# A change to a kernel

A Trainium2 kernel in Tile for eight cores. Each change is traced through the code before it is run; then its result is given, and at the end why.

## The inputs

From the reference program:

~~~python
kernel_name = 'mk_conv_preact_d4_conv_nchw2048_r4_1588b6'
~~~

The reference program's inputs, by name, type and shape, before any split over the cores:

~~~text
x: bfloat16 [4, 512, 16, 32]
L0_conv_gate_w: bfloat16 [8, 512]
L0_conv_w1: bfloat16 [8, 1024, 512]
L0_conv_w2: bfloat16 [8, 512, 1024]
L0_conv_w3: bfloat16 [8, 1024, 512]
L1_conv_w3: bfloat16 [512, 1, 3]
L1_conv_w7: bfloat16 [512, 1, 7]
L1_conv_w15: bfloat16 [512, 1, 15]
L1_conv_w_mix: bfloat16 [32, 96]
L2_conv_w3: bfloat16 [512, 1, 3]
L2_conv_w7: bfloat16 [512, 1, 7]
L2_conv_w15: bfloat16 [512, 1, 15]
L2_conv_w_mix: bfloat16 [32, 96]
L3_conv_w3: bfloat16 [512, 1, 3]
L3_conv_w7: bfloat16 [512, 1, 7]
L3_conv_w15: bfloat16 [512, 1, 15]
L3_conv_w_mix: bfloat16 [32, 96]
~~~

## The kernel

This version passes the check below.

~~~python
import contextlib
import numpy as np
import concourse.bass as bass
from concourse import mybir
from concourse.libnrt import PhysicalAddress, get_dma_mask_from_physical, logical_to_physical_core_id
BF = mybir.dt.bfloat16
F32 = mybir.dt.float32
I32 = mybir.dt.int32
U32 = mybir.dt.uint32
ALU = mybir.AluOpType
ACT = mybir.ActivationFunctionType
AX = mybir.AxisListType
GROUPS = [list(range(8))]
NT = 2048
D = 512
F = 1024
W = 96
TL = 32
HP = TL + 8 * W
TAPS = (3, 7, 15)
JB = (2, 3, 5)
JU = (6, 10, 18)
J4 = (8, 12, 20)
NN = 76
NH = 12
NTOK = 304
def input_shard_spec():
    return {}
def _consts():
    p = np.arange(128)
    cb = np.zeros((128, 512), np.float32)
    cb[:, 0:128] = np.eye(128)
    cb[:, 128:256] = (p[:, None] > p[None, :])
    cb[:, 256:384] = 1.0
    cb[:, 384:512] = p[None, :]
    cf = np.zeros((128, 136), np.float32)
    cf[:, 0:128] = (p[:, None] // 16 == p[None, :] // 16) / 16.0
    cf[:, 128:136] = np.arange(8)[None]
    return cb, cf
def kernel(tc, ins, outs, dbg=None):
    nc = tc.nc
    V, S, PE, GP, SY = nc.vector, nc.scalar, nc.tensor, nc.gpsimd, nc.sync
    xin = ins["x"][:, :, :, :].rearrange("b t h d -> (b t) (h d)")
    cbn, cfn = _consts()
    import ml_dtypes
    btab = nc.inline_tensor(cbn.astype(ml_dtypes.bfloat16), name="btab")
    ftab = nc.inline_tensor(cfn, name="ftab")
    hm = np.ones((8, 128, NN), np.float32)
    hm[0::2, :, 0:NH] = 0.0
    htab = nc.inline_tensor(hm.reshape(8, 128 * NN), name="htab")
    with contextlib.ExitStack() as es:
        cp = es.enter_context(tc.sbuf_pool(name="cp", bufs=1))
        wk = es.enter_context(tc.sbuf_pool(name="wk", bufs=2))
        ps = es.enter_context(tc.psum_pool(name="ps", bufs=2))
        pid_s = SY.partition_id()
        ET = mybir.EngineType
        es.enter_context(tc.manual_schedule(engines={ET.PE, ET.Activation, ET.DVE, ET.Pool, ET.SP}))
        def evac(eng, out, in_):
            (S.copy if eng == "S" else V.tensor_copy)(out=out, in_=in_)
        x_own = cp.tile([128, 3, D], BF, name="x_own")
        SY.dma_start(x_own[:, 1:3, :], xin[bass.ds(pid_s * 256, 256), :].rearrange("(b p) d -> p b d", p=128))
        perm = cp.tile([128, 128], BF, name="perm")
        cb = cp.tile([128, 512], BF, name="cb")
        S.dma_start(cb[:], btab[:, :])
        cf = cp.tile([128, 136], F32, name="cf")
        S.dma_start(cf[:], ftab[:, :])
        gate = cp.tile([8, D], BF, name="gate")
        SY.dma_start(gate[:], ins["L0_conv_gate_w"][:, :])
        ident, tri, ones, iot = (cb[:, 128 * i:128 * i + 128] for i in range(4))
        gsum = cf[:, 0:128]
        iota8 = cf[:, 128:136]
        junk = cp.tile([128, 512], BF, name="junk", tag="Sel")
        V.memset(junk[:], 0.0)
        mhalf = cp.tile([128, 4], F32, name="mhalf")
        V.memset(mhalf[:], -0.5)
        onesn = cp.tile([128, 128], BF, name="onesn")
        GP.memset(onesn[:], 1.0 / 8192.0)
        epst = cp.tile([128, 1], F32, name="epst")
        GP.memset(epst[:], 1e-5)
        actw = wk.tile([128, 1], F32, name="actw")
        S.activation(out=actw[:], in_=mhalf[:, 0:1], func=ACT.Silu)
        w1r = cp.tile([128, 8, D], BF, name="w1r", tag="rawA")
        w32r = cp.tile([128, 2, 4096], BF, name="w32r", tag="rawBC")
        w3r = w32r[:, 0].rearrange("p (b d) -> p b d", b=8)
        w2r = w32r[:, 1].rearrange("p (b f) -> p b f", b=4)
        SY.dma_start(w1r[:], ins["L0_conv_w1"][bass.ds(pid_s, 1), :, :].rearrange("o (b p) d -> p (o b) d", p=128))
        SY.dma_start(w3r, ins["L0_conv_w3"][bass.ds(pid_s, 1), :, :].rearrange("o (b p) d -> p (o b) d", p=128))
        SY.dma_start(x_own[:, 0, :], xin[bass.ds((pid_s * 256 + (NT - 128)) % NT, 128), :])
        wmix = cp.tile([32, 3, 96], BF, name="wmix")
        traw = cp.tile([128, 3, 100], BF, name="traw")
        ROFF = (0, 12, 40)
        SOFF = (0, 24, 64)
        for l in range(3):
            SY.dma_start(wmix[:, l, :], ins[f"L{l+1}_conv_w_mix"][:, :])
            for s, k in enumerate(TAPS):
                SY.dma_start(traw[:, l, ROFF[s]:ROFF[s] + 4 * k].rearrange("p (h k) -> p h k", k=k), ins[f"L{l+1}_conv_w{k}"][:, :, :].rearrange("(h p) o k -> p h (o k)", p=128))
        SY.dma_start(w2r, ins["L0_conv_w2"][bass.ds(pid_s, 1), :, :].rearrange("o (b p) f -> p (o b) f", p=128))
        hmask = cp.tile([128, NN], F32, name="hmask")
        SY.dma_start(hmask[:], htab[bass.ds(pid_s, 1), :].rearrange("o (p f) -> (o p) f", p=128))
        RP = cp.tile([128, 4, 3, 136], BF, name="RP")
        GP.memset(RP[:], 0.0)
        Ts = {}
        TAGS = {(1, 0): "w3T", (1, 1): "w2T", (2, 0): "xs0", (2, 1): "w1T", (2, 2): "rawBC"}
        def t_alloc(l, s):
            T = Ts[l, s] = cp.tile([128, 16, J4[s], 32], BF, name=f"T{l}{s}", tag=TAGS.get((l, s), f"T{l}{s}"))
            GP.memset(T[:, :, 0:2, :], 0.0)
        wup = ps.tile([128, 512], F32, name="wup", tag="Y")
        def warm(n, w=512):
            for _ in range(n):
                PE.matmul(wup[:, 0:w], lhsT=junk[:, 0:128], rhs=junk[:, 0:w], start=True, stop=True)
        for a in range(4):
            V.tensor_copy(out=perm[:, 32 * a:32 * a + 32], in_=cb[:, 32 * (3 - a):32 * (3 - a) + 32])
        warm(8)
        t_alloc(0, 2)
        t_alloc(0, 1)
        gT = cp.tile([128, 4, 8], BF, name="gT")
        sg = cp.tile([128, 8], F32, name="sg")
        mrn = cp.tile([128, 3, 3], F32, name="mrn")
        Mk = cp.tile([128, 3, 8], BF, name="Mk")
        Wg = cp.tile([128, 3, 8], F32, name="Wg")
        def gating(bs, first):
            n = len(bs)
            sl_ = slice(bs[0], bs[0] + n)
            def t(name, shape, dt=F32):
                return wk.tile([128, n] + shape, dt, name=f"{name}{n}", bufs=1)
            if first:
                gtp = ps.tile([128, 4, 8], BF, name="gtp", tag="sm")
                for c in range(4):
                    PE.transpose(gtp[:, c, :], gate[:, 128 * c:128 * c + 128], ident[0:8, 0:8])
            xtp = ps.tile([128, 8, 128], BF, name="xtp", tag="Y")
            for i, b in enumerate(bs):
                for c in range(4):
                    PE.transpose(xtp[:, i * 4 + c, :], x_own[:, b, 128 * c:128 * c + 128], ident)
            if first:
                S.copy(out=gT[:], in_=gtp[:])
                warm(3)
            xT = wk.tile([128, 8, 128], BF, name="xT", bufs=1)
            S.copy(out=xT[:, 0:4 * n, :], in_=xtp[:, 0:4 * n, :])
            st6 = t("st6", [6])
            mv = t("mv", [2])
            for i, b in enumerate(bs):
                V.bn_stats(out=st6[:, i, :], in_=x_own[:, b, :])
                V.bn_aggr(out=mv[:, i, :], in_=st6[:, i, :])
            me = t("me", [2])
            V.tensor_copy(out=me[:, :, 0], in_=mv[:, :, 0])
            V.tensor_tensor(out=me[:, :, 1], in0=mv[:, :, 0], in1=mv[:, :, 0], op=ALU.mult)
            V.tensor_tensor(out=me[:, :, 1], in0=me[:, :, 1], in1=mv[:, :, 1], op=ALU.add)
            yield
            gps = ps.tile([128, 2 * n], F32, name="gps", tag="sm")
            PE.matmul(gps[:], lhsT=gsum, rhs=me[:].rearrange("p b k -> p (b k)"), start=True, stop=True)
            gm = t("gm", [2])
            V.tensor_copy(out=gm[:].rearrange("p b k -> p (b k)"), in_=gps[:])
            var = t("var", [])
            V.tensor_tensor(out=var[:], in0=gm[:, :, 0], in1=gm[:, :, 0], op=ALU.mult)
            V.tensor_scalar(out=mrn[:, sl_, 0], in0=gm[:, :, 0], scalar1=-1.0, scalar2=None, op0=ALU.mult)
            V.scalar_tensor_tensor(out=var[:], in0=gm[:, :, 1], scalar=1e-5, in1=var[:], op0=ALU.add, op1=ALU.subtract)
            GP.tensor_tensor(out=mrn[:, sl_, 1], in0=var[:], in1=mhalf[:, 0:n], op=ALU.pow)
            lg = ps.tile([128, 3, 8], F32, name="lg", tag="sm")
            if first:
                for c in range(4):
                    PE.matmul(lg[:, 2, :], lhsT=ones, rhs=gT[:, c, :], start=(c == 0), stop=(c == 3))
                V.tensor_copy(out=sg[:], in_=lg[:, 2, :])
            for i in range(n):
                for c in range(4):
                    PE.matmul(lg[:, i, :], lhsT=xT[:, i * 4 + c, :], rhs=gT[:, c, :], start=(c == 0), stop=(c == 3))
            m8 = t("m8", [8])
            ix = t("ix", [8], U32)
            lc = t("lc", [8])
            for i, b in enumerate(bs):
                V.scalar_tensor_tensor(out=lc[:, i, :], in0=sg[:], scalar=mrn[:, b, 0:1], in1=lg[:, i, :], op0=ALU.mult, op1=ALU.add)
            for i, b in enumerate(bs):
                V.max(out=m8[:, i, :], in_=lc[:, i, :])
            for i, b in enumerate(bs):
                V.max_index(out=ix[:, i, :], in_max=m8[:, i, :], in_values=lc[:, i, :])
            yield
            ixf = t("ixf", [2])
            V.tensor_copy(out=ixf[:], in_=ix[:, :, 0:2])
            tk = t("tk", [2, 8])
            V.tensor_tensor(out=tk[:], in0=iota8.unsqueeze(1).unsqueeze(1).broadcast_to([128, n, 2, 8]), in1=ixf[:].unsqueeze(3).broadcast_to([128, n, 2, 8]), op=ALU.is_equal)
            V.tensor_tensor(out=Mk[:, sl_, :], in0=tk[:, :, 0, :], in1=tk[:, :, 1, :], op=ALU.add)
            yield
            V.tensor_tensor(out=mrn[:, sl_, 2], in0=mrn[:, sl_, 0], in1=mrn[:, sl_, 1], op=ALU.mult)
            yield
            dd = t("dd", [])
            V.tensor_tensor(out=dd[:], in0=m8[:, :, 0], in1=m8[:, :, 1], op=ALU.subtract)
            V.tensor_tensor(out=dd[:], in0=dd[:], in1=mrn[:, sl_, 1], op=ALU.mult)
            th = t("th", [])
            S.activation(out=th[:], in_=dd[:], func=ACT.Tanh, scale=0.5)
            yield
            gw = t("gw", [2])
            for k in range(2):
                V.tensor_scalar(out=gw[:, :, k], in0=th[:], scalar1=0.5 - k, scalar2=0.5, op0=ALU.mult, op1=ALU.add)
            V.tensor_tensor(out=tk[:], in0=tk[:], in1=gw[:].unsqueeze(3).broadcast_to([128, n, 2, 8]), op=ALU.mult)
            V.tensor_tensor(out=Wg[:, sl_, :], in0=tk[:, :, 0, :], in1=tk[:, :, 1, :], op=ALU.add)
            yield
        w1T = cp.tile([128, 4, F], BF, name="w1T", tag="w1T")
        w3T = cp.tile([128, 4, F], BF, name="w3T", tag="w3T")
        w2T = cp.tile([128, 8, D], BF, name="w2T", tag="w2T")
        def wtile(wr, c2):
            tp = ps.tile([128, 2, 1024], BF, name="tpw", tag="A")
            for c in range(2):
                for fb in range(8):
                    PE.transpose(tp[:, c, 128 * fb:128 * fb + 128], wr[:, fb, 128 * (2 * c2 + c):128 * (2 * c2 + c) + 128], ident)
            return tp
        def wevac(wT, c2, c, tp, eng):
            evac(eng, wT[:, 2 * c2 + c, :], tp[:, c, :])
        def w2piece(i, eng):
            tp = ps.tile([128, 1024], BF, name="tpw2", tag="Y")
            for f in range(2):
                for db in range(4):
                    PE.transpose(tp[:, 512 * f + 128 * db:512 * f + 128 * db + 128], w2r[:, db, 128 * (2 * i + f):128 * (2 * i + f) + 128], ident)
            evac(eng, w2T[:, 2 * i:2 * i + 2, :].rearrange("p f d -> p (f d)"), tp[:])
        G0 = gating([1, 2], True)
        next(G0)
        next(G0)
        tpa = wtile(w1r[:], 0)
        wevac(w1T, 0, 0, tpa, "S")
        wevac(w1T, 0, 1, tpa, "S")
        next(G0)
        SC = ps.tile([128, 3, 8], F32, name="SC", tag="sm")
        PE.matmul(SC[:, 1:3, :], lhsT=tri, rhs=Mk[:, 1:3, :], start=True, stop=False, skip_group_check=True)
        PE.matmul(SC[:, 1, :], lhsT=ones, rhs=Mk[:, 2, :], start=False, stop=True, skip_group_check=True)
        tpb = wtile(w1r[:], 1)
        warm(2)
        sla = wk.tile([128, 2, 8], F32, name="sla", bufs=1)
        V.tensor_scalar(out=sla[:], in0=Mk[:, 1:3, :], scalar1=1000.0, scalar2=float(W - 1 - 1000), op0=ALU.mult, op1=ALU.add)
        next(G0)
        xn0 = cp.tile([128, 2, D], BF, name="xn0")
        def norm0(b):
            V.tensor_scalar(out=xn0[:, b, :], in0=x_own[:, 1 + b, :], scalar1=mrn[:, 1 + b, 1:2], scalar2=mrn[:, 1 + b, 2:3], op0=ALU.mult, op1=ALU.add)
        norm0(0)
        sl2 = wk.tile([128, 16, 2], BF, name="sl2", bufs=1)
        V.tensor_tensor(out=sl2[:], in0=sla[:].rearrange("p b e -> p (b e)").unsqueeze(2).broadcast_to([128, 16, 2]), in1=SC[:, 1:3, :].rearrange("p b e -> p (b e)").unsqueeze(2).broadcast_to([128, 16, 2]), op=ALU.subtract)
        P = cp.tile([128, 2, 8, W], BF, name="P", tag="P")
        for b in range(2):
            V.tensor_tensor(out=P[:, b].rearrange("p e (x y) -> p e x y", y=2),
                            in0=iot[:, 0:W].rearrange("p (x y) -> p x y", y=2).unsqueeze(1).broadcast_to([128, 8, W // 2, 2]),
                            in1=sl2[:, 8 * b:8 * b + 8, :].unsqueeze(2).broadcast_to([128, 8, W // 2, 2]), op=ALU.is_equal)
            if b == 0:
                norm0(1)
        xs = [cp.tile([128, 8, 2, W], BF, name=f"xs{z}", tag=f"xs{z}") for z in range(2)]
        xr = [cp.tile([128, 8, 2, W], BF, name=f"xr{z}", tag=f"xr{z}") for z in range(2)]
        with tc.collective(replica_groups=GROUPS, shared_outs=[xr[0][:], xr[1][:]], sems=2) as cc:
            incs = []
            for z in range(2):
                for ci in range(2):
                    c = 2 * z + ci
                    if ci:
                        dpa = ps.tile([128, 2, 512], F32, name="dpa", tag="A")
                    for eh in range(2):
                        if ci:
                            dpf = dpa[:, eh, 0:4 * W]
                        else:
                            dpf = ps.tile([128, 4 * W], F32, name="dp", tag="Y")[:]
                        for b in range(2):
                            PE.matmul(dpf, lhsT=xn0[:, b, 128 * c:128 * c + 128], rhs=P[:, b, 4 * eh:4 * eh + 4, :].rearrange("p e w -> p (e w)"), start=(b == 0), stop=(b == 1))
                        evac("SV"[eh], xs[z][:, 4 * eh:4 * eh + 4, ci, :], dpf.rearrange("p (e w) -> p e w", w=W))
                incs.append(cc.remote_dma_broadcast_einops(xr[z][:].rearrange("p s c w -> p s (c w)"), xs[z][:].rearrange("p s c w -> p s (c w)"), remote_sem=cc.sems[z], rearrange="R P S F -> S P R F"))
            for z in range(2):
                cc.wait_inc(cc.sems[z], incs[z], acquire=[xr[z][:]])
        for b in range(4):
            for s, K in enumerate(TAPS):
                GP.tensor_copy(out=RP[:, b, :, SOFF[s]:SOFF[s] + 4 * JU[s]].rearrange("p l (h u) -> p l h u", u=JU[s])[:, :, :, b:b + K],
                               in_=traw[:, :, ROFF[s]:ROFF[s] + 4 * K].rearrange("p l (h k) -> p l h k", k=K))
        wevac(w1T, 1, 0, tpb, "S")
        wevac(w1T, 1, 1, tpb, "V")
        for c2 in range(2):
            tpc = wtile(w3r, c2)
            wevac(w3T, c2, 0, tpc, "S")
            wevac(w3T, c2, 1, tpc, "V")
        G1 = gating([0], False)
        next(G1)
        wsel = cp.tile([128, 4, 408, 2], BF, name="wsel")
        def taps(h4):
            tp = ps.tile([128, 512], F32, name="tapp", tag="Y")
            for b in range(4):
                PE.matmul(tp[32 * b:32 * b + 32, 0:408], lhsT=ident[:, 32 * h4:32 * h4 + 32], rhs=RP[:, b].rearrange("p l n -> p (l n)"), start=True, stop=True, skip_group_check=True)
            S.copy(out=wsel[:, h4], in_=tp[:, 0:408].unsqueeze(2).broadcast_to([128, 408, 2]))
        wmT = cp.tile([128, 3, 3, 32], BF, name="wmT")
        mp = ps.tile([128, 9, 32], F32, name="mp", tag="sm")
        for i in range(9):
            for b in range(4):
                PE.matmul(mp[32 * b:32 * b + 32, i, :], lhsT=wmix[:, i // 3, 32 * (i % 3):32 * (i % 3) + 32], rhs=ident[0:32, 0:32], start=(i == 0), stop=(i == 8), skip_group_check=True)
        S.copy(out=wmT[:].rearrange("p l i c -> p (l i) c"), in_=mp[:])
        rel = cp.tile([128, 3, 8], F32, name="rel")
        yr2 = cp.tile([128, 2, 8, 256], BF, name="yr2", tag="rawA")
        yr = [yr2[:, z] for z in range(2)]
        ys = cp.tile([128, 2, 8, 256], BF, name="ys", tag="w1T")
        Sel = cp.tile([128, 8, 4, NN], BF, name="Sel", tag="Sel")
        sTb = {1: cp.tile([128, 8, 128], BF, name="sT1", tag="P"), 2: cp.tile([128, 8, 128], BF, name="sT2", tag="xs1"), 0: cp.tile([128, 8, 128], BF, name="sT0")}
        def sel_build(b, e4):
            for e in range(e4 * 4, e4 * 4 + 4):
                V.tensor_scalar(out=sTb[b][:, e, :], in0=iot, scalar1=rel[:, b, e:e + 1], scalar2=Wg[:, b, e:e + 1], op0=ALU.is_equal, op1=ALU.mult)
        def sel_piece(b, e4, eng):
            tp = ps.tile([128, 4, 128], BF, name="tp", tag="Y")
            for k in range(4):
                PE.transpose(tp[:, k, :], sTb[b][:, e4 * 4 + k, :], ident)
            n0, n1, t0 = (0, NH, 80) if b == 0 else (NH + 32 * (b - 1), NH + 32 * b, 0)
            evac(eng, Sel[:, e4 * 4:e4 * 4 + 4, :, n0:n1], tp[:, :, t0:].rearrange("p e (n a) -> p e a n", a=4))
        t_alloc(0, 0)
        t_alloc(1, 2)
        cch = tc.collective(replica_groups=GROUPS, shared_outs=[yr2[:]], sems=2)
        ccy = cch.__enter__()
        def t_chunks(l, eng, s):
            if (l, s) not in Ts:
                t_alloc(l, s)
            T = Ts[l, s]
            for h in range(16):
                r = (16 * s + h) % 3
                o0 = l * 136 + SOFF[s] + (h // 4) * JU[s]
                eng.tensor_tensor(out=T[:, h, 2:, :].rearrange("p u (x y) -> p u x y", y=2),
                                  in0=wsel[:, h % 4, o0:o0 + JU[s], :].unsqueeze(2).broadcast_to([128, JU[s], 16, 2]),
                                  in1=wmT[:, l, r, :].rearrange("p (x y) -> p x y", y=2).unsqueeze(1).broadcast_to([128, JU[s], 16, 2]), op=ALU.mult)
                yield 0.05 + 0.0176 * JU[s]
        def all_chunks(lst):
            for l, s in lst:
                yield from t_chunks(l, V, s)
        chunks = all_chunks([(0, 2), (0, 1), (0, 0), (1, 2)])
        def fill(us):
            while us > 0:
                c = next(chunks, None)
                if c is None:
                    return
                us -= c
        hT = cp.tile([128, 8, HP], BF, name="hT", tag="hT")
        GP.memset(hT[:, :, 0:TL], 0.0)
        HC = 4 * W
        SB = [(1, 0), (1, 1), (2, 0), (2, 1), (0, 0), (0, 1)]
        def extra(i):
            if i == 0:
                next(G1)
            if i == 1:
                next(G1)
            if i == 2:
                next(G1)
                PE.matmul(SC[:, 0, :], lhsT=tri, rhs=Mk[:, 0, :], start=True, stop=True, skip_group_check=True)
                next(G0)
                next(G1)
            if i == 3:
                for b0, b1, k in ((0, 1, TL - 1), (1, 3, TL + W - 1)):
                    V.tensor_scalar(out=rel[:, b0:b1, :], in0=SC[:, b0:b1, :], scalar1=-1.0, scalar2=float(k), op0=ALU.mult, op1=ALU.add)
                next(G0)
            if i == 4:
                next(G1)
            if i < 4:
                taps(i)
            if 4 <= i < 8:
                w2piece(i - 4, "SV"[i % 2])
            if 7 <= i < 13:
                sel_build(*SB[i - 7])
            if i == 4:
                list(t_chunks(2, GP, 0))
            if i == 8:
                list(t_chunks(2, GP, 2))
            if i in (5, 6, 7):
                fill(0.3)
            if i >= 13:
                fill(0.7)
        for f in range(8):
            for hh in range(2):
                pp = ps.tile([128, 2, 512], F32, name="pp", tag="A")
                for i, wT in enumerate((w1T, w3T)):
                    for c in range(4):
                        PE.matmul(pp[:, i, 0:HC].rearrange("p (s w) -> p s w", w=W), lhsT=wT[:, c, 128 * f:128 * f + 128], rhs=xr[c // 2][:, 4 * hh:4 * hh + 4, c % 2, :], start=(c == 0), stop=(c == 3))
                sl = wk.tile([128, HC], BF, name="sl", bufs=3)
                S.activation(out=sl[:], in_=pp[:, 0, 0:HC], func=ACT.Silu)
                V.tensor_tensor(out=hT[:, f, TL + hh * HC:TL + hh * HC + HC], in0=sl[:], in1=pp[:, 1, 0:HC], op=ALU.mult)
                extra(2 * f + hh)
        if True:
            cc = ccy
            incs = []
            for z in range(2):
                for d2 in range(4):
                    yp = ps.tile([128, 2, 256], F32, name="yp", tag="Y")
                    for k in range(2):
                        d = 2 * d2 + k
                        for f in range(8):
                            PE.matmul(yp[:, k, :], lhsT=hT[:, f, W * d:W * d + 128], rhs=w2T[:, f, 256 * z:256 * z + 256], start=(f == 0), stop=(f == 7))
                    evac("S", ys[:, z, 2 * d2:2 * d2 + 2, :], yp[:])
                    fill(1.6)
                incs.append(cc.remote_dma_broadcast_einops(yr[z], ys[:, z], remote_sem=cc.sems[z], rearrange="R P S F -> S P R F"))
            for z in range(2):
                cc.wait_inc(cc.sems[z], incs[z], acquire=[yr[z]])
        cch.__exit__(None, None, None)
        for i in range(6):
            sel_piece(*SB[i], "SV"[i % 2])
        fill(99)
        list(t_chunks(1, GP, 1))
        list(t_chunks(1, GP, 0))
        list(t_chunks(2, GP, 1))
        S.activation(out=actw[:], in_=hT[:, 7, 0:1], func=ACT.Sqrt, scale=0.0)
        cv5 = cp.tile([128, 5, 16, NN], BF, name="cv5", tag="hT")
        xb = cp.tile([128, 16, NN], BF, name="xb0", tag="P")
        sq = cv5[:, 4]
        stp = ps.tile([128, 2, NN], F32, name="stp", tag="sm")
        def square(xb, h0, h1, n0):
            S.activation(out=sq[:, h0:h1, n0:], in_=xb[:, h0:h1, n0:], func=ACT.Square)
        def stats(stp, xb, h0, h1, n0, first, last):
            for h in range(h0, h1):
                PE.matmul(stp[:, 0, n0:], lhsT=onesn[:], rhs=xb[:, h, n0:], start=(first and h == h0), stop=False, skip_group_check=True)
            for h in range(h0, h1):
                PE.matmul(stp[:, 1, n0:], lhsT=onesn[:], rhs=sq[:, h, n0:], start=False, stop=(last and h == h1 - 1), skip_group_check=True)
        identp = ident.rearrange("p (n a) -> p a n", a=4)
        cpts = []
        for z in range(2):
            cpt = ps.tile([128, 2, 512], F32, name="cpt", tag="A")
            cpts.append(cpt[:, :, 0:NTOK].rearrange("p c (a n) -> p c a n", a=4))
            for ci in range(2):
                cc_ = slice(128 * (2 * z + ci), 128 * (2 * z + ci) + 128)
                PE.matmul(cpts[z][:, ci, :, 0:NH], lhsT=x_own[:, 0, cc_], rhs=identp[:, :, 20:32], start=True, stop=False, skip_group_check=True)
                for b in range(2):
                    PE.matmul(cpts[z][:, ci, :, NH + 32 * b:NH + 32 * b + 32], lhsT=x_own[:, 1 + b, cc_], rhs=identp, start=False, stop=False, skip_group_check=True)
        xnat = cp.tile([128, 4, 4, NN], BF, name="xnat", tag="xr1")
        sqn = sq.rearrange("p (c a) n -> p c a n", a=4)
        for z in range(2):
            for ci in range(2):
                for e in range(8):
                    PE.matmul(cpts[z][:, ci].rearrange("p a n -> p (a n)"), lhsT=yr[z][:, e, 128 * ci:128 * ci + 128], rhs=Sel[:, e].rearrange("p a n -> p (a n)"), start=False, stop=(e == 7), skip_group_check=True)
                evac("SV"[ci], xnat[:, 2 * z + ci], cpts[z][:, ci])
            S.activation(out=sqn[:, 2 * z:2 * z + 2], in_=xnat[:, 2 * z:2 * z + 2], func=ACT.Square)
            for a in range(4):
                for hh in range(4):
                    q = 3 - a
                    evac("V", xb[32 * q:32 * q + 32, 8 * z + hh:8 * z + 8:4, :], xnat[32 * hh:32 * hh + 32, 2 * z:2 * z + 2, a, :])
        for z in range(2):
            for k, src in ((0, xnat), (1, sqn)):
                for ci in range(2):
                    for a in range(4):
                        PE.matmul(stp[:, k, :], lhsT=onesn[:], rhs=src[:, 2 * z + ci, a, :], start=(z + k + ci + a == 0), stop=(z + k + ci + a == 6), skip_group_check=True)
        if dbg is not None:
            SY.dma_start(dbg["x1"][:, :], xb[:].rearrange("p h n -> p (h n)"))
        for l in range(3):
            n0 = 4 * l
            nw = NN - n0
            ng = 19 - l
            red = wk.tile([128, 2, 19], F32, name="red")
            V.tensor_reduce(out=red[:, :, l:], in_=stp[:, :, n0:].rearrange("p k (g f) -> p k g f", f=4), axis=AX.X, op=ALU.add)
            m2 = wk.tile([128, 19], F32, name="m2")
            V.tensor_tensor(out=m2[:, l:], in0=red[:, 0, l:], in1=red[:, 0, l:], op=ALU.mult)
            vv = wk.tile([128, 19], F32, name="vv")
            V.tensor_tensor(out=vv[:, l:], in0=red[:, 1, l:], in1=m2[:, l:], op=ALU.subtract)
            rn = wk.tile([128, 19], F32, name="rn")
            S.activation(out=vv[:, l:], in_=vv[:, l:], func=ACT.Sqrt, bias=epst[:])
            V.reciprocal(out=rn[:, l:], in_=vv[:, l:])
            re = wk.tile([128, 2, 19, 4], BF, name="re")
            V.tensor_tensor(out=re[:, 0, l:, :], in0=hmask[:].rearrange("p (g f) -> p g f", f=4)[:, l:, :], in1=rn[:, l:].unsqueeze(2).broadcast_to([128, ng, 4]), op=ALU.mult)
            V.scalar_tensor_tensor(out=re[:, 1, l:, :], in0=red[:, 0, l:].unsqueeze(2).broadcast_to([128, ng, 4]), scalar=-1.0, in1=re[:, 0, l:, :], op0=ALU.mult, op1=ALU.mult)
            ref = re[:].rearrange("p k g f -> p k (g f)")
            xn = cv5[:, 2 + l % 2]
            for g2 in range(2):
                for k, op in ((0, ALU.mult), (1, ALU.add)):
                    for g in (2 * g2, 2 * g2 + 1):
                        hs = slice(4 * g, 4 * g + 4)
                        V.tensor_tensor(out=xn[:, hs, n0:], in0=(xn if k else xb)[:, hs, n0:], in1=ref[:, k, n0:].unsqueeze(1).broadcast_to([128, 4, nw]), op=op)
            n1 = n0 + 4
            if l < 2:
                xb2 = cv5[:, l]
                stp = ps.tile([128, 2, NN], F32, name="stp", tag="sm")
            else:
                xb2 = cp.tile([128, 16, NN], BF, name="xb3", tag="xr0")[:]
                of = outs[0][:, :, :, :].rearrange("b t h d -> (b t) (h d)").rearrange("(s n a) c -> n s a c", s=8, a=4)
                fo2 = cp.tile([64, 2, 4, 8, 32], BF, name="fo2", tag="Sel")
                fin0 = cp.tile([64, 8, 1024], BF, name="fin0", tag="T01")
                fin1 = cp.tile([64, 8, 1024], BF, name="fin1", tag="w3T")
                fin = [fin0, fin1]
                cco = es.enter_context(tc.collective(replica_groups=GROUPS, shared_outs=[fin0[:], fin1[:]], sems=2))
                def to_tokens(h0, nh, eng):
                    tp = ps.tile([64, 4, 128], F32, name="tpo", tag="Y")
                    for k in range(nh):
                        PE.matmul(tp[:, k, :], lhsT=xb2[:, h0 + k, NH:], rhs=perm[:], start=(k == 0), stop=(k == nh - 1), skip_group_check=True)
                    evac(eng, fo2[:, h0 // 8, :, h0 % 8:h0 % 8 + nh, :], tp[:, 0:nh].rearrange("p h (a d) -> p a h d", a=4))
                def send(z):
                    for arm in tc.SwitchCoreId([ET.Pool], n=256):
                        me = arm.logical % 8
                        phys = [logical_to_physical_core_id(arm.logical - me + r, arm.node_id_4) for r in range(8)]
                        masks = [get_dma_mask_from_physical(p, phys[0]) for p in phys]
                        to = PhysicalAddress.from_phys(phys[0], node_id=arm.node_id_4)
                        if me:
                            cco.remote_dma(fin[z][:, me, :], fo2[:, z].rearrange("p a h d -> p (a h d)"), remote_sem=cco.sems[z], pid=to.pnc, routing_id=to.rid, dma_engine_mask=masks[me])
                        else:
                            cco.wait_entry_barrier(synchronizes=[fin[z][:, 1:, :]])
                            cco.wait_inc(cco.sems[z], sum(bin(m).count("1") for m in masks[1:]), acquire=[fin[z][:, 1:, :]])
            for g in range(4):
                if g % 2 == 0:
                    cv = ps.tile([128, 2, 512], F32, name="cv", tag="A")
                cvg = cv[:, g % 2, 0:4 * NN].rearrange("p (h n) -> p h n", n=NN)
                first = True
                for hh in range(4):
                    if l == 2 and g >= 2 and hh == 1:
                        for h0 in ((0, 4), (8,))[g - 2]:
                            to_tokens(h0, 4, "S")
                        if g == 2:
                            send(0)
                    h = 4 * g + hh
                    o = cvg[:, hh, n1:]
                    for i3 in range(3):
                        i_ = 3 * h + i3
                        s, hs = i_ // 16, i_ % 16
                        J = JB[s]
                        Th = Ts[l, s][:, hs, :, :].rearrange("p u d -> p (u d)")
                        for j in range(J):
                            jj = J - 1 - j
                            rhs = xn[:, hs, n1 - j:NN - j]
                            PE.matmul(o, lhsT=Th[:, 128 * jj:128 * jj + 128], rhs=rhs, start=first, stop=(hh == 3 and i3 == 2 and jj == 0), skip_group_check=True)
                            first = False
                V.tensor_tensor(out=xb2[:, 4 * g:4 * g + 4, n1:], in0=cvg[:, :, n1:], in1=xb[:, 4 * g:4 * g + 4, n1:], op=ALU.add)
                if l == 2 and g == 3:
                    to_tokens(12, 2, "S")
                    to_tokens(14, 2, "V")
                    send(1)
                if l < 2:
                    square(xb2, 4 * g, 4 * g + 4, n1)
                    if g:
                        stats(stp, xb2, 4 * g - 4, 4 * g, n1, g == 1, False)
                    if g == 3:
                        stats(stp, xb2, 12, 16, n1, False, True)
            xb = xb2
            if dbg is not None:
                GP.memset(xb2[:, :, 0:n1], 0.0)
                SY.dma_start(dbg[f"x{l+2}"][:, :], xb2.rearrange("p h n -> p (h n)"))
        for z in range(2):
            with tc.If(pid_s == 0):
                SY.dma_start(of[:, 0, :, 256 * z:256 * z + 256], fo2[:, z].rearrange("p a h d -> p a (h d)"))
                for a in range(4):
                    SY.dma_start(of[:, 1:, a, 256 * z:256 * z + 256], fin[z][:, 1:, 256 * a:256 * a + 256])
~~~

## The check

Each version is built for the chip and then run in the instruction-level simulator with its race detector on. The run must end, and the outputs must be finite and agree with the reference within bounds. A version can fail by a data race, a semaphore race, a deadlock, NaN or inf, wrong values, a read of memory that it has not written, or a refusal by the build. The simulator fills memory that was never written with NaN and refuses most reads of bytes that still belong to an earlier tile. Tile gives a tile its slot at its first write; tiles of one tag take their slots in the order in which the code first writes them, while other ready work may be reordered; a deadlock over slots is found when the kernel is built.

## Change 1, to the kernel above

~~~diff
--- before.py
+++ after.py
@@ -33,7 +33,8 @@
     cb[:, 128:256] = (p[:, None] > p[None, :])
     cb[:, 256:384] = 1.0
     cb[:, 384:512] = p[None, :]
-    cf = np.zeros((128, 136), np.float32)
+    cf = np.zeros((128, 137), np.float32)
+    cf[80:, 136] = 1.0
     cf[:, 0:128] = (p[:, None] // 16 == p[None, :] // 16) / 16.0
     cf[:, 128:136] = np.arange(8)[None]
     return cb, cf
@@ -62,7 +63,7 @@
         perm = cp.tile([128, 128], BF, name="perm")
         cb = cp.tile([128, 512], BF, name="cb")
         S.dma_start(cb[:], btab[:, :])
-        cf = cp.tile([128, 136], F32, name="cf")
+        cf = cp.tile([128, 137], F32, name="cf")
         S.dma_start(cf[:], ftab[:, :])
         gate = cp.tile([8, D], BF, name="gate")
         SY.dma_start(gate[:], ins["L0_conv_gate_w"][:, :])
@@ -283,6 +284,8 @@
                 PE.matmul(mp[32 * b:32 * b + 32, i, :], lhsT=wmix[:, i // 3, 32 * (i % 3):32 * (i % 3) + 32], rhs=ident[0:32, 0:32], start=(i == 0), stop=(i == 8), skip_group_check=True)
         S.copy(out=wmT[:].rearrange("p l i c -> p (l i) c"), in_=mp[:])
         rel = cp.tile([128, 3, 8], F32, name="rel")
+        lred = cp.tile([128, 1], F32, name="lred")
+        full = cp.tile([128, 1], I32, name="full")
         yr2 = cp.tile([128, 2, 8, 256], BF, name="yr2", tag="rawA")
         yr = [yr2[:, z] for z in range(2)]
         ys = cp.tile([128, 2, 8, 256], BF, name="ys", tag="w1T")
@@ -333,6 +336,7 @@
                 next(G1)
             if i == 2:
                 next(G1)
+                V.tensor_scalar(out=Mk[:, 0, :], in0=Mk[:, 0, :], scalar1=cf[:, 136:137], scalar2=None, op0=ALU.mult)
                 PE.matmul(SC[:, 0, :], lhsT=tri, rhs=Mk[:, 0, :], start=True, stop=True, skip_group_check=True)
                 next(G0)
                 next(G1)
@@ -342,6 +346,14 @@
                 next(G0)
             if i == 4:
                 next(G1)
+                late = wk.tile([128, 3, 8], BF, name="late", bufs=1)
+                V.tensor_scalar(out=late[:, 0, :], in0=rel[:, 0, :], scalar1=0.0, scalar2=None, op0=ALU.is_lt)
+                V.tensor_scalar(out=late[:, 1:3, :], in0=rel[:, 1:3, :], scalar1=float(TL), scalar2=None, op0=ALU.is_lt)
+                V.tensor_tensor(out=late[:], in0=late[:], in1=Mk[:], op=ALU.mult)
+                lsum = ps.tile([128, 24], F32, name="lsum", tag="sm")
+                PE.matmul(lsum[:], lhsT=ones, rhs=late[:].rearrange("p b e -> p (b e)"), start=True, stop=True)
+                V.tensor_reduce(out=lred[:], in_=lsum[:], axis=AX.X, op=ALU.add)
+                V.tensor_copy(out=full[:], in_=lred[:])
             if i < 4:
                 taps(i)
             if 4 <= i < 8:
@@ -384,6 +396,46 @@
         cch.__exit__(None, None, None)
         for i in range(6):
             sel_piece(*SB[i], "SV"[i % 2])
+        over = nc.values_load(full[0:1, 0:1], engines=(ET.PE, ET.Activation, ET.DVE, ET.SP), min_val=0, max_val=1 << 20)
+        xd = cp.tile([128, 4, 384], BF, name="xd", tag="w3T")
+        acc = cp.tile([128, 3, D], F32, name="acc", tag="w2T")
+        fb = cp.tile([128, 12, 512], BF, name="fb", tag="hT")
+        with tc.If(over != 0):
+            for b in range(3):
+                V.tensor_scalar(out=fb[:, 0, :], in0=x_own[:, b, :], scalar1=mrn[:, b, 1:2], scalar2=mrn[:, b, 2:3], op0=ALU.mult, op1=ALU.add)
+                tp = ps.tile([128, 4, 128], BF, name="tpd", tag="Y")
+                for c in range(4):
+                    PE.transpose(tp[:, c, :], fb[:, 0, 128 * c:128 * c + 128], ident)
+                S.copy(out=xd[:, :, 128 * b:128 * b + 128], in_=tp[:])
+                V.tensor_copy(out=acc[:, b, :], in_=x_own[:, b, :])
+            for e in range(8):
+                ya = ps.tile([128, 2, 512], F32, name="ya", tag="A")
+                yb = ps.tile([128, 512], F32, name="yb", tag="sm")
+                pp = ps.tile([128, 2, 512], F32, name="ppd", tag="A")
+                for f in range(8):
+                    raw = fb[:, 3 * (f % 2):3 * (f % 2) + 3, :]
+                    wt = fb[:, 6:9, :]
+                    fs = slice(128 * f, 128 * f + 128)
+                    SY.dma_start(raw[:, 0, :], ins["L0_conv_w1"][e, fs, :])
+                    SY.dma_start(raw[:, 1, :], ins["L0_conv_w3"][e, fs, :])
+                    SY.dma_start(raw[:, 2, :].rearrange("p (b f) -> p b f", b=4), ins["L0_conv_w2"][e, :, fs].rearrange("(b p) f -> p b f", p=128))
+                    for k in range(3):
+                        tp = ps.tile([128, 4, 128], BF, name="tpd", tag="Y")
+                        for c in range(4):
+                            PE.transpose(tp[:, c, :], raw[:, k, 128 * c:128 * c + 128], ident)
+                        evac("SVS"[k], wt[:, k, :], tp[:].rearrange("p c f -> p (c f)"))
+                    for k in range(2):
+                        for c in range(4):
+                            PE.matmul(pp[:, k, 0:384], lhsT=wt[:, k, 128 * c:128 * c + 128], rhs=xd[:, c, :], start=(c == 0), stop=(c == 3))
+                    S.activation(out=fb[:, 9, 0:384], in_=pp[:, 0, 0:384], func=ACT.Silu)
+                    V.tensor_tensor(out=fb[:, 10, 0:384], in0=fb[:, 9, 0:384], in1=pp[:, 1, 0:384], op=ALU.mult)
+                    for b in range(3):
+                        PE.matmul(yb[:] if b == 2 else ya[:, b, :], lhsT=fb[:, 10, 128 * b:128 * b + 128], rhs=wt[:, 2, :], start=(f == 0), stop=(f == 7), skip_group_check=True)
+                for b in range(3):
+                    V.scalar_tensor_tensor(out=acc[:, b, :], in0=yb[:] if b == 2 else ya[:, b, :], scalar=Wg[:, b, e:e + 1], in1=acc[:, b, :], op0=ALU.mult, op1=ALU.add)
+            for b in range(3):
+                V.tensor_copy(out=x_own[:, b, :], in_=acc[:, b, :])
+            V.memset(Sel[:], 0.0)
         fill(99)
         list(t_chunks(1, GP, 1))
         list(t_chunks(1, GP, 0))
~~~

### Trace

1. Hunks in order.
   - `_consts`: `cf` goes from 136 to 137 fp32 columns; column 136 is 1.0 on rows 80 to 127.
   - The `cf` tile becomes `[128, 137]`; the DMA from `ftab` keeps matching shapes.
   - New small `cp` tiles: `lred` (F32) and `full` (I32), both `[128, 1]`.
   - `extra(2)`: an in-place DVE multiply of `Mk[:, 0, :]` before the `SC[:, 0, :]` matmul.
   - `extra(4)`: `late` in `wk`, `lsum` in PSUM tag `sm`, then a reduction into `lred` and a cast into `full`.
   - After the `sel_piece` loop: `values_load` on four engines; `xd` in tag `w3T`, `acc` in tag `w2T`, `fb` in tag `hT`; a `tc.If` over PE, ACT, DVE and SP with PSUM tags `Y`, `A`, `sm`. It rewrites `x_own` and zeroes `Sel`.

2. Mask. Does zeroing rows below 80 spoil the halo slots? `tri` counts rows p greater than the column, so a token at row 80 or above counts only rows above itself, all still unmasked. `sel_piece` takes block 0 with `t0 = 80`, so tokens 0 to 79 never enter `Sel`. The surviving `rel` values are unchanged. `cf[:, 136:137]` is a `[P, 1]` fp32 scalar in SBUF, which the Trainium skill's VectorE page allows beside a bf16 stream.

3. Is `Mk[:, 0]` written by then? G1 is advanced once before the loop, then at i = 0, i = 1 and i = 2. Its third advance, at i = 1, writes `Mk[:, sl_, :]` with `sl_ = 0:1`. The multiply at i = 2 follows it, and Tile supplies the read-after-write dependency.

4. `extra(4)`. `rel` is written in `extra(3)` for b = 0 and b = 1 to 2. `late` covers 3 x 8 values, all written by the two `is_lt` lines before the multiply by `Mk`. `lsum` is `[128, 24]` fp32, 96 bytes of one bank, from one matmul with start and stop. The reduction outputs fp32, and its count is at most 3 * 8 * 128 = 3072, exact in fp32 and below `1 << 20`. `full[0:1, 0:1]` is therefore written before its load.

5. Tag `sm` has two slots. `SC` holds one until `rel` is formed in `extra(3)`. `mp`, G1's `gps` and G1's `lg` pass through the other. `lg` is last read in `extra(0)` and `SC` in `extra(3)`, so `lsum` finds a slot at `extra(4)`. Inside the If `yb` is used eight times, and `stp` is first written later. No cycle arises here.

6. Tag `A` has two slots of two banks. For e = 0, `pp` is first written at f = 0 before `ya`; they take the two slots. For e = 1, the new `pp` needs the old `pp`, last read by the `V.tensor_tensor` at f = 7; the new `ya` needs the old `ya`, last read by the `acc` update. The last trip, e = 7, is the same. Each `ya[:, b, :]` is 512 fp32, one whole bank, and `yb` is another, so their three open accumulation groups do not share a zero region. `tpd` is 1 KiB in tag `Y`.

7. Tag `w3T`: `w3T` is last read in the up-projection loop. `xd` is 4 * 384 * 2 = 3072 bytes and fits in a slot sized by `fin1` at 16384. The next user, `T10`, is first written after the If by `list(t_chunks(1, GP, 0))`. In code order this is w3T, xd, T10, fin1, with no old reader behind a new writer.

8. Tag `w2T`: `w2T` is last read by the `yp` matmuls, before the If. `acc` is 3 * 512 * 4 = 6144 bytes, under T11's 16 * 12 * 32 * 2 = 12288. `T11` follows the If. This order also holds.

9. Tag `hT`: `hT` is 8 * 800 * 2 = 12800 bytes, `fb` 12 * 512 * 2 = 12288, `cv5` 5 * 16 * 76 * 2 = 12160. Size fits. Is every reader of `hT` ahead of the first write of `fb`? The `yp` matmuls are. But after the If and after `list(t_chunks(2, GP, 1))` stands an unchanged line: `S.activation(out=actw[:], in_=hT[:, 7, 0:1], func=ACT.Sqrt, scale=0.0)`. It reads `hT` after `fb` is first written by `V.tensor_scalar(out=fb[:, 0, :], ...)` inside the If.

10. Consequence. Pool `cp` has `bufs=1`, so tag `hT` has one slot. The release of `hT` depends on all its accessors, that activation included. `fb` cannot take the slot until then. The activation is on ACT, behind the If, and ACT takes part in the If: its registers are loaded for `ET.Activation` and it executes `S.copy(out=xd...)`. `tc.manual_schedule` lists ACT, DVE, PE, Pool and SP, so ACT's queue appears to keep the written order. The ACT If body also waits on DVE's `fb[:, 0, :]` through the PE transposes. So `fb` waits for `hT`'s release, which waits for the activation, which waits for the If, which waits for `fb`.

11. Could the branch not taken avoid it? The slot is assigned when the kernel is scheduled, whatever `over` is. Could the activation move ahead of the If? Its data is ready, but under a manual schedule that would need ACT to leave its written order. Before the change `cv5` was the next user of the tag and its first write came after the activation, so no such cycle existed.

12. Remaining places. `x_own` is rewritten at the end of the If, before the residual matmuls read it. `Sel` is fully written by six `sel_piece` calls before, and zeroed on the fallback path only. No Pool instruction is inside the If, matching the four loaded engines. `raw` alternates between columns 0 to 2 and 3 to 5 of `fb`, apart from `wt` at 6 to 8 and the products at 9 and 10.

13. Weighing. The mask, counters, PSUM tags and other reused tags close. The `hT` tag does not: one slot, a new tenant first written before the old tenant's last read. This is certain at build on the written order, ahead of any numerical question. The forecast is a slot deadlock found when the kernel is built, with `fb` waiting on `hT`.

Verdict before the run: it deadlocks (chance of passing: 7 in 100).

### Result

The version deadlocked.

~~~text
concourse.bass_interp.DeadlockException: Deadlock detected!
Tile fb_1095 (needed by I-1096, BassTileConditionalBlock from kernel.py::403) is waiting for a slot of tag 'hT' of pool 'cp' (bufs=1); all of that tag's slots are held by hT_457.
If the tiles on a line above must be live at the same time, raise bufs= for their tag or give some of them another tag.
Core 0, ins I-3349, InstTensorTensor from kernel.py::314 deadlocked waiting for instruction I-1096, BassTileConditionalBlock from kernel.py::403 to start in instruction I-3349
Core 0, ins I-3351, InstMemset from kernel.py::107 deadlocked waiting for instruction I-1104, InstTensorCopy from kernel.py::410 to start in instruction I-3351
Core 0, ins I-3352, InstTensorTensor from kernel.py::314 deadlocked waiting for instruction I-3351, InstMemset from kernel.py::107 to start in instruction I-3352
Core 0, ins I-3352, InstTensorTensor from kernel.py::314 deadlocked waiting for instruction I-1104, InstTensorCopy from kernel.py::410 to start in instruction I-3352
Core 0, ins I-3353, InstTensorTensor from kernel.py::314 deadlocked waiting for instruction I-3352, InstTensorTensor from kernel.py::314 to start in instruction I-3353
Core 0, ins I-3353, InstTensorTensor from kernel.py::314 deadlocked waiting for instruction I-1104, InstTensorCopy from kernel.py::410 to start in instruction I-3353
Core 0, ins I-3354, InstTensorTensor from kernel.py::314 deadlocked waiting for instruction I-3353, InstTensorTensor from kernel.py::314 to start in instruction I-3354
Core 0, ins I-3355, InstTensorTensor from kernels/kernel.p
~~~

## Trying a fix

Steps 9 and 10 found this fault: `fb_1095`, needed by conditional block I-1096, waits for tag `hT` (bufs=1), held by `hT_457`. The late `ACT.Sqrt` activation must stop reading `hT`; `epst` suits it, since scale 0.0 discards the value.

~~~diff
--- before.py
+++ after.py
@@ -441,5 +441,5 @@
         list(t_chunks(1, GP, 0))
         list(t_chunks(2, GP, 1))
-        S.activation(out=actw[:], in_=hT[:, 7, 0:1], func=ACT.Sqrt, scale=0.0)
+        S.activation(out=actw[:], in_=epst[:], func=ACT.Sqrt, scale=0.0)
         cv5 = cp.tile([128, 5, 16, NN], BF, name="cv5", tag="hT")
         xb = cp.tile([128, 16, NN], BF, name="xb0", tag="P")
~~~

The last readers of `hT` become the `yp` matmuls, ahead of the If, so `fb` gets the slot and `cv5` follows it. `epst` is a written `[128, 1]` tile in a tag of its own, and no space is added. The orders of `w3T`, `w2T`, `A` and `sm` close on recount. What remains is a fault hidden behind the deadlock, in the register load or in the branch itself; that risk is moderate. Chance of passing: 82 in 100.

The patched version passed the check.

The run confirms that the slot deadlock is gone and that no second fault showed on the path it ran; the patched version was not run on a chip. The patch cures the fault, adds no order and keeps the whole change. The cause's "must stop reading `hT`" is too strong: by the code, writing the activation before the If would also break the cycle. Whether the run took the fallback is not shown, so its arithmetic is not proven.

## Why change 1 failed

The rule that decides the case is that a slot is released only after all accessors of its tile, a dummy read included, even one whose value scale 0.0 throws away. The rule comes from the tile framework and the message, the cycle from the code. Before the change the next user of the tag was `cv5`, created after the activation, so that read came before the new tenant's first write.

On a chip. The build stops while the instructions are being ordered, so no program exists and nothing reaches a chip.

The trace in hindsight. The forecast was right. Steps 9 and 10 decided it. Step 10's queue order was hedged with "appears"; the deadlock bears it out, and the patched version passes with only that read moved to `epst`.
The patched version carries the same mask, counter and PSUM lines, so the closings of steps 2 to 8 agree with that result for the path it ran; whether it ran the fallback is not shown.

To carry over. When a new tile takes over a single-slot tag, find the old tile's last access in the written order, including dummy reads such as an activation-table warm-up. That access must be able to run without waiting for the new tile's first write. Where the first write is in a conditional block and the queues keep the written order, an access written after the block on an engine that the block uses waits for the block, and so closes a cycle.
